# A change to a kernel

A Trainium2 kernel in Tile. Each change is traced through the code before it is run; then its result is given, and at the end why.

## The inputs

From the reference program:

~~~python
kernel_name = 'mk_adj_resnorm_d1_adj_512_9267eb'
def setup_inputs(seed: int = 0):
    np.random.seed(seed)
    _w = jnp.asarray
    def _rec_inputs():
        import jax
        import jax.numpy as jnp
        _gk = jax.random.key(seed)
        x = -0.0002928 + 1 * jax.random.normal(jax.random.fold_in(_gk, 1), (16, 1024, 512), jnp.float32)
        _w = (1.0 + jnp.arange(1024, dtype=jnp.float32)) ** -0.5
        _w = _w / _w.mean()
        _pij = jnp.clip(0.00390625 * _w[:, None] * _w[None, :], 0.0, 1.0)
        _a = jax.random.uniform(jax.random.fold_in(_gk, 2), (1024, 1024)) < _pij
        _af = _a.astype(jnp.float32)
        adj = _af
        return x, adj
    x, adj = _rec_inputs()
    def _L0_gnn_setup():
        import jax, jax.numpy as jnp
        import numpy as np
        B, N, D, H = (4, 2048, 512, 8)
        HD = D // H
        key = jax.random.key(seed)
        ks = jax.random.split(key, 10)
        x = jax.random.normal(ks[0], (B, N, D), dtype=jnp.float32)
        adj = (jax.random.uniform(ks[1], (N, N)) < 0.1).astype(jnp.float32)
        s = 1.0 / np.sqrt(D)
        Wq = jax.random.normal(ks[2], (D, D), dtype=jnp.float32) * s
        Wk = jax.random.normal(ks[3], (D, D), dtype=jnp.float32) * s
        Wv = jax.random.normal(ks[4], (D, D), dtype=jnp.float32) * s
        Wo = jax.random.normal(ks[5], (D, D), dtype=jnp.float32) * s
        bq = jnp.zeros((D,), jnp.float32)
        bk = jnp.zeros((D,), jnp.float32)
        bv = jnp.zeros((D,), jnp.float32)
        bo = jnp.zeros((D,), jnp.float32)
        return {'x': x, 'adj': adj, 'Wq': Wq, 'bq': bq, 'Wk': Wk, 'bk': bk, 'Wv': Wv, 'bv': bv, 'Wo': Wo, 'bo': bo}
    _L0_gnn_all = _L0_gnn_setup()
    _L0_gnn_in = {k: v for k, v in _L0_gnn_all.items() if k in ('Wq', 'bq', 'Wk', 'bk', 'Wv', 'bv', 'Wo', 'bo', )}
    del _L0_gnn_all
    return {
        "x": x,
        "adj": adj,
        "L0_gnn_Wq": _L0_gnn_in["Wq"],
        "L0_gnn_bq": _L0_gnn_in["bq"],
        "L0_gnn_Wk": _L0_gnn_in["Wk"],
        "L0_gnn_bk": _L0_gnn_in["bk"],
        "L0_gnn_Wv": _L0_gnn_in["Wv"],
        "L0_gnn_bv": _L0_gnn_in["bv"],
        "L0_gnn_Wo": _L0_gnn_in["Wo"],
        "L0_gnn_bo": _L0_gnn_in["bo"],
    }
~~~

## The kernel

This version passes the check below.

~~~python
from contextlib import ExitStack
import concourse.bass as bass
import concourse.tile as tile
from concourse import mybir
from concourse.bass import ds, ts
from concourse.masks import make_identity
from concourse._compat import with_exitstack
F32 = mybir.dt.float32
BF16 = mybir.dt.bfloat16
I32 = mybir.dt.int32
AF = mybir.ActivationFunctionType
OP = mybir.AluOpType
AX = mybir.AxisListType
HEADS = 8
EPS = 1e-5
NEG = 1e9
LIMIT = 28.0
OWN = (7, 3, 3, 1, 1, 2, 2, 2)
BLOCKS = (5, 2, 1, 2, 2, 1, 1, 1)
DEGREE = (80, 16, 16, 16, 16, 16, 16, 16)
AHEAD = 8
KG_BUFS, QG_BUFS, QT_BUFS, PV_BUFS = 8, 4, 3, 5
NO_ROW = 65536.0
LAZY = 2
ROWS = 3
EARLY = 10
LEAD_IN = 34
EDGES_FROM = (-33, -20, -16, -12, -8, -4, 1, 6)
PRODUCT = 0.86
SUM = 0.87
TRANSPOSE = 0.44
LEAD_SHARE = 3.45
P = 128
def tile_general(tc, ident, W, wk, wv, bias_qk, bo_bc, x, adj, out):
    nc = tc.nc
    B, N, D = x.shape
    HD = D // HEADS
    NPAIR = D // P
    NT = N // P
    HALF = N // 2
    scale = 1.0 / HD ** 0.5
    with tc.tile_pool(name="gwork", bufs=1) as work, tc.tile_pool(name="gsmall", bufs=2) as small, \
            tc.tile_pool(name="gpsum", bufs=1, space=bass.MemoryType.PSUM) as psum:
        W = dict(W)
        for name, w in (("k", wk), ("v", wv)):
            W[name] = work.tile([P, NPAIR, D], F32, name=f"g_w{name}")
            nc.sync.dma_start(W[name], w.rearrange("(c p) e -> p c e", p=P))
        neg_half = work.tile([P, 1], F32, name="g_neg_half")
        nc.gpsimd.memset(neg_half, -0.5)
        with tc.For_i(0, B, 1) as b:
            xs = work.tile([P, NT, D], F32, name="g_x")
            nc.sync.dma_start(xs, x[ds(b, 1), :, :].rearrange("o (t p) d -> p (o t) d", p=P))
            xT = work.tile([P, NPAIR, N], F32, name="g_xT")
            for c in range(NPAIR):
                p = psum.tile([P, 2, HALF], F32, tag="g_big", name=f"g_pxT_{c}", bufs=3)
                for t in range(NT):
                    nc.tensor.transpose(p[:, t // 4, ts(t % 4, P)], xs[:, t, ts(c, P)], ident)
                nc.vector.tensor_copy(xT[:, c, :], p.rearrange("p a n -> p (a n)"))
            v = work.tile([P, NT, D], F32, name="g_v")
            for t in range(NT):
                p = psum.tile([P, 2, HALF], F32, tag="g_big", name=f"g_pv_{t}", bufs=3)
                for c in range(NPAIR):
                    nc.tensor.matmul(p[:, 0, :], xT[:, c, ts(t, P)], W["v"][:, c, :], start=(c == 0), stop=(c == NPAIR - 1))
                nc.scalar.copy(v[:, t, :], p[:, 0, :])
            oT = work.tile([P, NPAIR, N], F32, name="g_oT")
            for hp in range(NPAIR):
                qk = []
                for i, name in enumerate("qk"):
                    p = psum.tile([P, 2, HALF], F32, tag="g_big", name=f"g_p{name}_{hp}", bufs=3)
                    for c in range(NPAIR):
                        for n in range(2):
                            nc.tensor.matmul(
                                p[:, n, :], W[name][:, c, ts(hp, P)], xT[:, c, ts(n, HALF)],
                                start=(c == 0), stop=(c == NPAIR - 1),
                            )
                    s = work.tile([P, N], F32, tag=f"g_{name}T", name=f"g_{name}T_{hp}")
                    k = i * NPAIR + hp
                    nc.vector.tensor_scalar(
                        s, p.rearrange("p a n -> p (a n)"), bias_qk[:, k:k + 1], scale if i == 0 else 1.0,
                        op0=OP.add, op1=OP.mult,
                    )
                    qk.append(s)
                q, k = qk
                for qt in range(NT):
                    m = work.tile([P, N], F32, tag="g_m", name=f"g_m_{hp}_{qt}", bufs=2)
                    nc.sync.dma_start(m, adj[ds(qt * P, P), :])
                    nc.gpsimd.tensor_scalar(m, m, -1.0, NEG, op0=OP.add, op1=OP.mult)
                    av = psum.tile([P, P], F32, tag="g_av", name=f"g_av_{hp}_{qt}")
                    for h in range(2):
                        sc = psum.tile([P, 2, HALF], F32, tag="g_big", name=f"g_sc_{hp}_{qt}_{h}", bufs=3)
                        for n in range(2):
                            nc.tensor.matmul(
                                sc[:, n, :], q[ts(h, HD), ts(qt, P)], k[ts(h, HD), ts(n, HALF)], start=True, stop=True
                            )
                        e = work.tile([P, N], F32, tag="g_e", name=f"g_e_{hp}_{qt}_{h}", bufs=2)
                        st = small.tile([P, 3], F32, name="g_st")
                        nc.vector.tensor_tensor_reduce(
                            out=e, in0=sc.rearrange("p a n -> p (a n)"), in1=m,
                            scale=-1.0, scalar=3.0e38, op0=OP.add, op1=OP.min, accum_out=st[:, 0:1],
                        )
                        nc.scalar.activation(e, e, AF.Exp, bias=st[:, 0:1], scale=-1.0, accum_out=st[:, 1:2])
                        nc.vector.reciprocal(st[:, 2:3], st[:, 1:2])
                        nc.vector.tensor_scalar(e, e, st[:, 2:3], None, op0=OP.mult)
                        pt = psum.tile([P, 2, HALF], F32, tag="g_big", name=f"g_pt_{hp}_{qt}_{h}", bufs=3)
                        for t in range(NT):
                            nc.tensor.transpose(pt[:, t // 4, ts(t % 4, P)], e[:, ts(t, P)], ident)
                        eT = work.tile([P, NT, P], F32, tag="g_eT", name=f"g_eT_{hp}_{qt}_{h}", bufs=2)
                        nc.scalar.copy(eT.rearrange("p t q -> p (t q)"), pt.rearrange("p a n -> p (a n)"))
                        for t in range(NT):
                            nc.tensor.matmul(
                                av[ts(h, HD), :], v[:, t, ds(hp * P + h * HD, HD)], eT[:, t, :],
                                start=(t == 0), stop=(t == NT - 1),
                            )
                    nc.vector.tensor_copy(oT[:, hp, ts(qt, P)], av)
            for t in range(NT):
                p = psum.tile([P, 2, HALF], F32, tag="g_big", name=f"g_po_{t}", bufs=3)
                for c in range(NPAIR):
                    nc.tensor.matmul(p[:, 0, :], oT[:, c, ts(t, P)], W["o"][:, c, :], start=(c == 0), stop=(c == NPAIR - 1))
                y = xs[:, t, :]
                nc.vector.tensor_tensor(y, p[:, 0, :], y, op=OP.add)
                nc.vector.tensor_tensor(y, y, bo_bc, op=OP.add)
                stats = small.tile([P, nc.vector.BN_STATS_DIM], F32, name="g_stats")
                mv = small.tile([P, nc.vector.BN_AGGR_DIM], F32, name="g_mv")
                nc.vector.bn_stats(stats, y)
                nc.vector.bn_aggr(mv, stats)
                rstd = small.tile([P, 1], F32, name="g_rstd")
                nc.vector.tensor_scalar(rstd, mv[:, 1:2], EPS, None, op0=OP.add)
                nc.gpsimd.tensor_tensor(rstd, rstd, neg_half, op=OP.pow)
                nc.vector.tensor_scalar(y, y, mv[:, 0:1], rstd, op0=OP.subtract, op1=OP.mult)
            nc.sync.dma_start(out[ds(b, 1), :, :].rearrange("o (t p) d -> p (o t) d", p=P), xs)
@with_exitstack
def kernel_body(
    ctx: ExitStack,
    tc: tile.TileContext,
    x: bass.AP,
    adj: bass.AP,
    wq: bass.AP,
    bq: bass.AP,
    wk: bass.AP,
    bk: bass.AP,
    wv: bass.AP,
    bv: bass.AP,
    wo: bass.AP,
    bo: bass.AP,
    out: bass.AP,
):
    nc = tc.nc
    B, N, D = x.shape
    HD = D // HEADS
    NPAIR = D // P
    NT = N // P
    HALF = N // 2
    HD2 = D // 2
    scale = 1.0 / HD ** 0.5
    assert N == 1024 and D == 512 and HD == 64 and max(BLOCKS) <= NT
    NS = sum(BLOCKS)
    NB = NS + sum(OWN)
    first = [sum(BLOCKS[:t]) for t in range(NT)]
    own = [sum(OWN[:t]) for t in range(NT)]
    const = ctx.enter_context(tc.tile_pool(name="const", bufs=1))
    ident = const.tile([P, P], F32, name="ident")
    make_identity(nc, ident)
    W = {}
    for name in "qo":
        W[name] = const.tile([P, NPAIR, D], F32, name=f"w{name}")
    bias_qk = const.tile([P, 2 * NPAIR], F32, name="bias_qk")
    bo_bc = const.tile([P, D], F32, name="bo_bc")
    flag = const.tile([1, 1], I32, name="flag")
    def broadcast(t, v):
        nc.scalar.dma_start(t, bass.AP(tensor=v.tensor, offset=v.offset, ap=[[0, P], [1, D]]))
    def load_w(t, w):
        nc.scalar.dma_start(t, w.rearrange("(c p) e -> p c e", p=P))
    with ExitStack() as main:
        one = main.enter_context(tc.tile_pool(name="one", bufs=1))
        work = main.enter_context(tc.tile_pool(name="work", bufs=1))
        small = main.enter_context(tc.tile_pool(name="small", bufs=4))
        psum = main.enter_context(tc.tile_pool(name="psum", bufs=1, space=bass.MemoryType.PSUM))
        dram = main.enter_context(tc.tile_pool(name="dram", bufs=1, space=bass.MemoryType.DRAM))
        def fill_psum(name):
            return psum.tile([P, HALF], F32, tag="fill", name=name, bufs=4)
        neg_half = one.tile([P, 1], F32, name="neg_half")
        nc.gpsimd.memset(neg_half, -0.5)
        neg_one = one.tile([P, 1], F32, name="neg_one")
        nc.gpsimd.memset(neg_one, -1.0)
        mean = one.tile([P, 1], F32, name="mean")
        nc.gpsimd.memset(mean, 1.0 / N)
        place = one.tile([P, N], F32, name="place")
        nc.gpsimd.iota(place, pattern=[[1, N]], base=1, channel_multiplier=0, allow_small_or_imprecise_dtypes=True)
        placed = one.tile([P, max(BLOCKS)], F32, name="placed")
        nc.gpsimd.iota(placed, pattern=[[P, max(BLOCKS)]], base=1, channel_multiplier=1, allow_small_or_imprecise_dtypes=True)
        query = one.tile([P, NT], F32, name="query")
        nc.gpsimd.iota(query, pattern=[[P, NT]], base=0, channel_multiplier=1, allow_small_or_imprecise_dtypes=True)
        before = one.tile([P, P], F32, name="before")
        bq_bc = one.tile([P, D], F32, name="bq_bc")
        bk_norm = one.tile([P, 1], F32, name="bk_norm")
        B11, B21, B22, T1, T2, T3, T4 = (
            one.tile([P, 2, D], F32, name=name) for name in ("b11", "b21", "b22", "t1", "t2", "t3", "t4")
        )
        B12 = [None]
        sums = one.tile([P, NS, P], F32, name="sums")
        key_row = one.tile([P, NB], I32, name="key_row")
        query_row = one.tile([P, NS], I32, name="query_row")
        absent = one.tile([P, NB - NS], F32, name="absent")
        check = one.tile([P, 2 * NT], F32, name="check")
        gmax = one.tile([P, 2 * B], F32, name="gmax")
        kv_rows = [dram.tile([N + 1, 2 * D], F32, name=f"kv_rows_{i}") for i in range(ROWS)]
        q_rows = [dram.tile([N, D], F32, name=f"q_rows_{i}") for i in range(ROWS)]
        zero = work.tile([1, D], F32, tag="q", name="zero", bufs=2)
        nc.gpsimd.memset(zero, 0.0)
        bias_rows = one.tile([2 * NPAIR, P], F32, name="bias_rows")
        bv_rows = one.tile([NPAIR, P], F32, name="bv_rows")
        def loads():
            load_w(W["q"], wq)
            broadcast(bq_bc, bq)
            nc.vector.tensor_scalar(bq_bc, bq_bc, scale, None, op0=OP.mult)
            yield
            B12[0] = work.tile([P, 2, D], F32, tag="kv", name="b12", bufs=5)
            load_w(B11, wk[0:HD2, :])
            load_w(B21, wk[HD2:D, :])
            load_w(B12[0], wv[0:HD2, :])
            load_w(B22, wv[HD2:D, :])
            for _ in range(3):
                yield
            load_w(W["o"], wo)
            for i in range(ROWS):
                nc.scalar.dma_start(kv_rows[i][N:N + 1, 0:D], zero)
            nc.vector.tensor_scalar(before, place[:, 0:P], -1.0, query[:, 0:1], op0=OP.add, op1=OP.is_gt)
            yield
            nc.vector.tensor_tensor(T1, B12[0], B11, op=OP.subtract)
            yield
            nc.vector.tensor_tensor(T2, B22, T1, op=OP.subtract)
            yield
            nc.vector.tensor_tensor(T3, B22, B12[0], op=OP.subtract)
            nc.vector.tensor_tensor(T4, B21, T2, op=OP.subtract)
            yield
            broadcast(bo_bc, bo)
            nc.scalar.dma_start(bias_rows[0:NPAIR, :], bq.rearrange("(c p) -> c p", p=P))
            nc.scalar.dma_start(bias_rows[NPAIR:, :], bk.rearrange("(c p) -> c p", p=P))
            nc.scalar.dma_start(bv_rows, bv.rearrange("(c p) -> c p", p=P))
        def bias_setup():
            bk_bc = work.tile([P, D], F32, tag="y", name="bk_bc", bufs=4)
            broadcast(bk_bc, bk)
            yield
            n8 = small.tile([P, HEADS], F32, name="bk_norms")
            nc.vector.tensor_tensor(bk_bc, bk_bc, bk_bc, op=OP.mult)
            nc.vector.tensor_reduce(n8, bk_bc.rearrange("p (h d) -> p h d", d=HD), axis=AX.X, op=OP.add)
            nc.vector.tensor_reduce(bk_norm, n8, axis=AX.X, op=OP.max)
            yield
            pb = fill_psum("pb")
            nc.tensor.transpose(pb[:, 0:2 * NPAIR], bias_rows, ident[:2 * NPAIR, :2 * NPAIR])
            nc.tensor.transpose(pb[:, 2 * NPAIR:3 * NPAIR], bv_rows, ident[:NPAIR, :NPAIR])
            yield
            nc.vector.tensor_copy(bias_qk, pb[:, 0:2 * NPAIR])
            bv_col = one.tile([P, NPAIR], F32, name="bv_col")
            nc.vector.tensor_copy(bv_col, pb[:, 2 * NPAIR:3 * NPAIR])
            bvb = work.tile([P, NPAIR, P], F32, tag="y", name="bvb", bufs=4)
            nc.vector.tensor_copy(bvb, bv_col[:, :, None].to_broadcast([P, NPAIR, P]))
            yield
            pb = fill_psum("pb3")
            for c in range(NPAIR):
                nc.tensor.matmul(pb, bvb[:, c, :], W["o"][:, c, :], start=(c == 0), stop=(c == NPAIR - 1))
            yield
            nc.vector.tensor_tensor(bo_bc, pb, bo_bc, op=OP.add)
        now, plan, rest, urgent = [0], {}, {}, []
        def later(k, fn):
            plan.setdefault(now[0] + k, []).append(fn)
        def later_last(k, fn):
            rest.setdefault(now[0] + k, []).append(fn)
        def edges(t):
            nb, J, K = BLOCKS[t], DEGREE[t], OWN[t]
            a = work.tile([P, N], F32, tag="kv", name=f"a_{t}", bufs=5)
            nc.sync.dma_start(a, adj[ds(t * P, P), :])
            for _ in range(3):
                yield
            v = work.tile([P, N], F32, tag="kv", name=f"codes_{t}", bufs=5)
            nc.gpsimd.tensor_tensor(v, a, place[:, 0:N], op=OP.mult)
            st = small.tile([P, 4], F32, name="est")
            deg, end, lim, off = (st[:, i:i + 1] for i in range(4))
            kl = small.tile([P, J + 2], F32, tag=f"kl{J}", name=f"kl_{t}", bufs=2)
            kr = small.tile([P, max(OWN)], F32, tag="kr", name=f"kr_{t}", bufs=2)
            yield
            nc.scalar.activation(a, a, AF.Copy, accum_out=deg)
            nc.scalar.activation(a, a, AF.Square, bias=neg_one, scale=2.0)
            nc.scalar.activation(a, a, AF.Square, bias=neg_one, accum_out=check[:, t:t + 1])
            yield
            for r in range(J // 8):
                nc.vector.max(out=kl[:, ts(r, 8)], in_=v)
                if r < J // 8 - 1:
                    nc.vector.scalar_tensor_tensor(
                        v, v, kl[:, r * 8 + 7:r * 8 + 8], v, op0=OP.is_lt, op1=OP.mult
                    )
                    yield
            nc.vector.tensor_scalar(off, kl[:, 0:1], 0.0, N + 1.0, op0=OP.is_le, op1=OP.mult)
            nc.vector.tensor_tensor(kl[:, 0:1], kl[:, 0:1], off, op=OP.add)
            rows, missing = kr[:, 0:K], absent[:, own[t]:own[t] + K]
            nc.vector.tensor_scalar(rows, kl[:, 0:K], -1.0, float(N), op0=OP.add, op1=OP.min)
            nc.vector.tensor_scalar(missing, rows, 0.0, None, op0=OP.is_lt)
            yield
            nc.vector.scalar_tensor_tensor(
                key_row[:, NS + own[t]:NS + own[t] + K], missing, NO_ROW, rows, op0=OP.mult, op1=OP.max
            )
            nc.vector.tensor_scalar(missing, missing, -NEG, None, op0=OP.mult)
            nc.vector.tensor_scalar(deg, deg, -float(K), 0.0, op0=OP.add, op1=OP.max)
            yield
            po = fill_psum(f"poff_{t}")
            nc.tensor.matmul(po[:, 0:1], before, deg, start=True, stop=True)
            yield
            nc.vector.tensor_copy(off, po[:, 0:1])
            nc.vector.tensor_scalar(kl[:, J:J + 1], po[:, 0:1], -float(K), None, op0=OP.add)
            nc.vector.tensor_copy(kl[:, J + 1:J + 2], query[:, t:t + 1])
            nc.vector.tensor_tensor(end, off, deg, op=OP.add)
            nc.vector.tensor_scalar(lim, end, -float(nb * P), 0.0, op0=OP.add, op1=OP.max)
            nc.vector.scalar_tensor_tensor(
                check[:, NT + t:NT + t + 1], deg, float(K - J), lim, op0=OP.add, op1=OP.max
            )
            of = work.tile([P, max(BLOCKS) * P], F32, tag="of", name=f"of_{t}", bufs=1)
            o, span = of[:, 0:nb * P], place[:, 0:nb * P]
            nc.vector.tensor_scalar(o, span, off, None, op0=OP.is_gt)
            nc.vector.scalar_tensor_tensor(o, span, end, o, op0=OP.is_le, op1=OP.mult)
            yield
            step = min(nb, HALF // (J + 2))
            assert step * J <= D
            for i0 in range(0, nb, step):
                n = min(step, nb - i0)
                g0 = first[t] + i0
                pg = fill_psum(f"pe_{t}_{i0}")
                g = pg[:, 0:n * (J + 2)].rearrange("p (n j) -> p n j", n=n)
                for i in range(n):
                    nc.tensor.matmul(g[:, i, :], of[:, ts(i0 + i, P)], kl, start=True, stop=True)
                yield
                e = small.tile([P, 2, n], F32, tag=f"ee{n}", name=f"ee_{t}_{i0}", bufs=2)
                m = work.tile([P, D], F32, tag="qk", name=f"em_{t}_{i0}", bufs=2)[:, 0:n * J].rearrange("p (n j) -> p n j", n=n)
                nc.vector.tensor_tensor(e[:, 0, :], placed[:, i0:i0 + n], g[:, :, J], op=OP.subtract)
                nc.vector.tensor_tensor(
                    m, place[:, None, 0:J].to_broadcast([P, n, J]), e[:, 0, :, None].to_broadcast([P, n, J]),
                    op=OP.is_equal,
                )
                nc.vector.tensor_tensor(m, g[:, :, 0:J], m, op=OP.mult)
                nc.vector.tensor_reduce(e[:, 1, :], m, axis=AX.X, op=OP.add)
                nc.vector.tensor_scalar(e[:, 1, :], e[:, 1, :], -1.0, None, op0=OP.add)
                nc.vector.tensor_scalar(e[:, 0, :], e[:, 1, :], 0.0, NO_ROW, op0=OP.is_lt, op1=OP.mult)
                nc.vector.tensor_tensor(key_row[:, g0:g0 + n], e[:, 1, :], e[:, 0, :], op=OP.max)
                nc.vector.tensor_copy(query_row[:, g0:g0 + n], g[:, :, J + 1])
            for i0 in range(0, nb, 4):
                n = min(4, nb - i0)
                pt = fill_psum(f"pof_{t}_{i0}")
                for i in range(n):
                    nc.tensor.transpose(pt[:, ts(i, P)], of[:, ts(i0 + i, P)], ident)
                yield
                nc.scalar.copy(
                    sums[:, first[t] + i0:first[t] + i0 + n, :], pt[:, 0:n * P].rearrange("p (n q) -> p n q", n=n)
                )
        X, XT, SX, KV, VSUM, NRM, Y, OT, PS = {}, {}, {}, {}, {}, {}, {}, {}, {}
        set_up = {}
        def load_x(b, t):
            if b < B:
                X[b, t] = work.tile([P, D], F32, tag="x", name=f"x_{b}_{t}", bufs=3)
                nc.sync.dma_start(X[b, t], x[b, ds(t * P, P), :])
        def transpose_x(b, t):
            def pe():
                xs = X.pop((b, t))
                p = fill_psum(f"pxT_{b}_{t}")
                for c in range(NPAIR):
                    nc.tensor.transpose(p[:, ts(c, P)], xs[:, ts(c, P)], ident)
                def out():
                    XT[b, t] = work.tile([P, D], F32, tag="xT", name=f"xT_{b}_{t}", bufs=4)
                    nc.scalar.copy(XT[b, t], p)
                    n = b * NT + t + 3
                    load_x(n // NT, n % NT)
                    if t % 2 and (b, t) != (0, 1):
                        later(1, combine)
                def combine():
                    s = [work.tile([P, HD2], F32, tag=f"s{i}", name=f"s{i}_{b}_{t}", bufs=1 + i // 4) for i in (1, 2, 3, 4)]
                    x0, x1 = XT[b, t - 1], XT[b, t]
                    nc.vector.tensor_tensor(s[0], x1[:, 0:HD2], x1[:, HD2:D], op=OP.add)
                    nc.vector.tensor_tensor(s[2], x0[:, 0:HD2], x1[:, 0:HD2], op=OP.subtract)
                    nc.vector.tensor_tensor(s[1], s[0], x0[:, 0:HD2], op=OP.subtract)
                    nc.vector.tensor_tensor(s[3], x0[:, HD2:D], s[1], op=OP.subtract)
                    SX[b, t // 2] = s
                later(1, out)
            return [(TRANSPOSE, pe, None)]
        def product(name, lhs, w, out):
            def unit(c):
                if c == 0:
                    PS[name] = fill_psum(name)
                p = PS[name]
                nc.tensor.matmul(p, lhs()[:, ts(c, P)], w[:, c, :], start=(c == 0), stop=(c == NPAIR - 1))
                if c == NPAIR - 1:
                    del PS[name]
                    later(1, lambda: out(p))
            return [(PRODUCT, lambda c=c: unit(c), None) for c in range(NPAIR)]
        def norm(b, t, i, s):
            if t == 0 and i == 0:
                NRM[b] = work.tile([P, 2, NT, HEADS], F32, tag="nrm", name=f"nrm_{b}", bufs=2)
            for h in range(HEADS):
                sq = work.tile([P, HD], F32, tag="sq", name=f"sq_{b}_{t}_{i}_{h}", bufs=2)
                nc.scalar.activation(sq, s[:, ts(h, HD)], AF.Square, accum_out=NRM[b][:, i, t, h:h + 1])
        def pair(b, j):
            tt = 2 * j, 2 * j + 1
            R = {}
            def new_kv(i):
                KV[b, tt[i]] = work.tile([P, 2 * D], F32, tag="kv", name=f"kv_{b}_{tt[i]}", bufs=5)
                return KV[b, tt[i]]
            def out_q(i, p):
                assert gathered[0] >= NB * (b - ROWS + 1)
                q = work.tile([P, D], F32, tag="q", name=f"q_{b}_{tt[i]}", bufs=2)
                nc.vector.scalar_tensor_tensor(q, p, scale, bq_bc, op0=OP.mult, op1=OP.add)
                nc.sync.dma_start(q_rows[b % ROWS][ds(tt[i] * P, P), :], q)
                later_last(1, lambda: norm(b, tt[i], 0, q))
            def out_k(i, p):
                kv = new_kv(i)
                nc.scalar.copy(kv[:, 0:D], p)
                later_last(1, lambda: norm(b, tt[i], 1, kv[:, 0:D]))
            def out_v(i, p):
                nc.scalar.copy(KV[b, tt[i]][:, D:], p)
                send(i)
            def send(i):
                kv = KV[b, tt[i]]
                nc.sync.dma_start(kv_rows[b % ROWS][ds(tt[i] * P, P), :], kv)
                R["sent"] = R.get("sent", 0) + 1
                if R["sent"] == 2:
                    later(1, add_v)
                    if j == NT // 2 - 1:
                        later(2, lambda: urgent.append(mean_pe))
            def add_v():
                kv = [KV.pop((b, t))[:, D:] for t in tt]
                if j == 0:
                    VSUM[b] = work.tile([P, D], F32, tag="vsum", name=f"vsum_{b}", bufs=1)
                    nc.vector.tensor_tensor(VSUM[b], kv[0], kv[1], op=OP.add)
                else:
                    for v in kv:
                        nc.vector.tensor_tensor(VSUM[b], VSUM[b], v, op=OP.add)
            def mean_pe():
                p = fill_psum(f"pm_{b}")
                nc.tensor.matmul(p[0:1, :], mean, VSUM.pop(b), start=True, stop=True)
                def out():
                    m = work.tile([1, D], F32, tag="q", name=f"mean_{b}", bufs=2)
                    nc.scalar.copy(m, p[0:1, :])
                    nc.sync.dma_start(kv_rows[b % ROWS][N:N + 1, D:], m)
                    set_up[b] = True
                    nrm = NRM.pop(b)
                    for i in range(2):
                        nc.vector.tensor_reduce(
                            gmax[:, i * B + b:i * B + b + 1], nrm[:, i, :, :], axis=AX.XY, op=OP.max
                        )
                later(1, out)
            def lhs(i):
                return lambda: XT[b, tt[i]]
            q0, q1 = (product(f"pq_{b}_{tt[i]}", lhs(i), W["q"], lambda p, i=i: out_q(i, p)) for i in range(2))
            n = b * NT + 2 * j + 2
            xt = [u for t in (n, n + 1) if t < B * NT for u in transpose_x(t // NT, t % NT)]
            if (b, j) == (0, 0):
                def plain(i, name, top, bottom, out):
                    def unit(c):
                        if c == 0:
                            PS[name] = fill_psum(name)
                        w = top() if c < 2 else bottom
                        nc.tensor.matmul(PS[name], XT[b, tt[i]][:, ts(c, P)], w[:, c % 2, :], start=(c == 0), stop=(c == 3))
                        if c == 3:
                            p = PS.pop(name)
                            later(1, lambda: out(i, p))
                    return [(PRODUCT, lambda c=c: unit(c), None) for c in range(NPAIR)]
                units = q0 + q1 + xt
                for i in range(2):
                    units += plain(i, f"pk_{i}", lambda: B11, B21, out_k)
                for i in range(2):
                    units += plain(i, f"pv_{i}", lambda: B12[0], B22, out_v)
                return units
            def a(i, h):
                return XT[b, tt[i]][:, ts(h, HD2)]
            def unit(bank, left, right, first, after, need):
                def pe():
                    if first:
                        R[bank] = fill_psum(f"p{bank}_{b}_{j}") if bank[0] == "p" else psum.tile(
                            [P, HALF], F32, tag=bank, name=f"{bank}_{b}_{j}", bufs=1
                        )
                    l = left()
                    for c in range(2):
                        nc.tensor.matmul(
                            R[bank], l[:, ts(c, P)], right[:, c, :], start=(first and c == 0), stop=(c == 1),
                            skip_group_check=True,
                        )
                    later(1, after)
                return [(2 * PRODUCT, pe, lambda: (need is None or need in R) and (b, j) in SX)]
            def temp(name):
                R[name] = work.tile([P, D], F32, tag=name, name=f"{name}_{b}_{j}", bufs=1)
                return R[name]
            def out_e():
                nc.scalar.copy(temp("e"), R["x"])
            def out_w():
                nc.vector.tensor_tensor(temp("w"), R["p6"], R["e"], op=OP.add)
            def out_g():
                nc.vector.tensor_tensor(temp("g"), R["p7"], R["w"], op=OP.add)
            def out_k1():
                kv = KV[b, tt[1]]
                nc.vector.tensor_tensor(kv[:, 0:D], R["p4"], R["g"], op=OP.add)
                send(1)
                later_last(1, lambda: norm(b, tt[1], 1, kv[:, 0:D]))
            def out_v1():
                nc.vector.tensor_tensor(new_kv(1)[:, D:], R["z"], R["g"], op=OP.add)
                R["v1"] = True
            def out_v0():
                nc.vector.tensor_tensor(KV[b, tt[0]][:, D:], R["z"], R["w"], op=OP.add)
                send(0)
            def s(i):
                return lambda: SX[b, j][i - 1]
            units = []
            units += unit("x", lambda: a(0, 0), B11, True, out_e, None)
            units += unit("p6", s(2), T2, True, out_w, None)
            units += q0
            units += unit("x", lambda: a(0, 1), B21, False, lambda: out_k(0, R["x"]), "e")
            units += unit("p7", s(3), T3, True, out_g, None)
            units += xt
            units += unit("z", s(1), T1, True, out_v1, None)
            units += q1
            units += unit("p4", lambda: a(1, 1), T4, True, out_k1, None)
            units += unit("z", s(4), B22, False, out_v0, "v1")
            return units
        loaded = {}
        def load_y(b, t):
            Y[b, t] = work.tile([P, D], F32, tag="y", name=f"y_{b}_{t}", bufs=4)
            loaded[b, t] = now[0]
            nc.sync.dma_start(Y[b, t], x[b, ds(t * P, P), :])
            later(2, lambda: nc.gpsimd.tensor_tensor(Y[b, t], Y[b, t], bo_bc, op=OP.add))
        def finish(b, t):
            def out(p):
                OT.pop((b, t))
                y = Y[b, t]
                st = small.tile([P, 5], F32, name="stats", bufs=6)
                nc.vector.scalar_tensor_tensor(y, p, 1.0, y, op0=OP.mult, op1=OP.add, accum_out=st[:, 0:1])
                def centre():
                    nc.vector.tensor_scalar(st[:, 1:2], st[:, 0:1], -1.0 / D, None, op0=OP.mult)
                def spread():
                    sq = work.tile([P, D], F32, tag="ysq", name=f"ysq_{b}_{t}", bufs=1)
                    nc.scalar.activation(sq, y, AF.Square, bias=st[:, 1:2], accum_out=st[:, 2:3])
                def root():
                    nc.gpsimd.tensor_scalar(st[:, 2:3], st[:, 2:3], 1.0 / D, EPS, op0=OP.mult, op1=OP.add)
                    nc.gpsimd.tensor_tensor(st[:, 3:4], st[:, 2:3], neg_half, op=OP.pow)
                    nc.gpsimd.tensor_tensor(st[:, 4:5], st[:, 3:4], st[:, 1:2], op=OP.mult)
                def norm_out():
                    nc.scalar.activation(y, y, AF.Identity, bias=st[:, 4:5], scale=st[:, 3:4])
                    nc.sync.dma_start(out_ap[b, ds(t * P, P), :], y)
                    del Y[b, t]
                later(1, centre)
                later_last(1, spread)
                later(2, root)
                later_last(4, norm_out)
            out_ap = out_dram
            return product(f"po_{b}_{t}", lambda: OT[b, t], W["o"], out)
        KG, QG, PV, PSUM, QT = {}, {}, {}, {}, {}
        blocks = [(b, t, i) for b in range(B) for t in range(NT) for i in range(OWN[t] + BLOCKS[t])]
        def gather(n):
            b, t, i = blocks[n]
            if i == 0:
                QT[b, t] = work.tile([P, D], F32, tag="qt", name=f"qt_{b}_{t}", bufs=QT_BUFS)
                nc.sync.dma_start(QT[b, t], q_rows[b % ROWS][ds(t * P, P), :])
            if i < OWN[t]:
                g = NS + own[t] + i
            else:
                g = first[t] + i - OWN[t]
                QG[n] = work.tile([P, D], F32, tag="qg", name=f"qg_{n}", bufs=QG_BUFS)
                nc.gpsimd.indirect_dma_start(
                    out=QG[n], out_offset=None, in_=q_rows[b % ROWS],
                    in_offset=bass.IndirectOffsetOnAxis(ap=query_row[:, g:g + 1], axis=0),
                )
            KG[n] = work.tile([P, 2 * D], F32, tag="kvg", name=f"kvg_{n}", bufs=KG_BUFS)
            nc.gpsimd.indirect_dma_start(
                out=KG[n], out_offset=None, in_=kv_rows[b % ROWS],
                in_offset=bass.IndirectOffsetOnAxis(ap=key_row[:, g:g + 1], axis=0),
                bounds_check=N, oob_is_err=False,
            )
        S = {}
        QK = {}
        def products(n):
            b, t, i = blocks[n]
            if i < OWN[t]:
                q = QT[b, t] if i < OWN[t] - 1 else QT.pop((b, t))
            else:
                q = QG.pop(n)
            QK[n] = work.tile([P, D], F32, tag="qk", name=f"qk_{n}", bufs=2)
            nc.vector.tensor_tensor(QK[n], q, KG[n][:, 0:D], op=OP.mult)
        def scores(n):
            S[n] = small.tile([P, HEADS], F32, tag="s", name=f"s_{n}", bufs=4)
            nc.vector.tensor_reduce(S[n], QK.pop(n).rearrange("p (h d) -> p h d", d=HD), axis=AX.X, op=OP.add)
        def exponentials(n):
            b, t, i = blocks[n]
            if i == 0:
                PV[n] = work.tile([P, D + HEADS], F32, tag="pv0", name=f"pv_{n}", bufs=2)
            else:
                PV[n] = work.tile([P, D + HEADS], F32, tag="pv", name=f"pv_{n}", bufs=PV_BUFS)
            bias = absent[:, own[t] + i:own[t] + i + 1] if i < OWN[t] else 0.0
            nc.scalar.activation(PV[n][:, D:], S.pop(n), AF.Exp, bias=bias)
        def by_act(n):
            b, t, i = blocks[n]
            return 0 < i < OWN[t] or ((b == B - 1 or i >= OWN[t]) and n % 2 == 0)
        def weigh(n):
            v, pv = KG.pop(n), PV[n]
            if by_act(n):
                for h in range(HEADS):
                    nc.scalar.activation(
                        pv[:, ts(h, HD)], v[:, ds(D + h * HD, HD)], AF.Copy, scale=pv[:, D + h:D + h + 1]
                    )
                return
            nc.vector.tensor_tensor(
                pv[:, 0:D].rearrange("p (h d) -> p h d", d=HD),
                v[:, D:].rearrange("p (h d) -> p h d", d=HD),
                pv[:, D:, None].to_broadcast([P, HEADS, HD]), op=OP.mult,
            )
        def add_own(n):
            b, t, i = blocks[n]
            pv = PV.pop(n)
            if i == 0:
                PV[b, t] = pv
            else:
                nc.vector.tensor_tensor(PV[b, t], PV[b, t], pv, op=OP.add)
        def add_up(n):
            b, t, i = blocks[n]
            i -= OWN[t]
            if i == 0:
                PSUM[b, t] = psum.tile([P, 2, HALF], F32, tag="sum", name=f"sum_{b}_{t}", bufs=1)
            m, pv = sums[:, first[t] + i, :], PV.pop(n)
            kw = dict(start=(i == 0), stop=(i == BLOCKS[t] - 1))
            nc.tensor.matmul(PSUM[b, t][:, 0, 0:HD2], m, pv[:, 0:HD2], **kw)
            nc.tensor.matmul(PSUM[b, t][:, 1, 0:HD2 + HEADS], m, pv[:, HD2:], **kw)
        def normalise(b, t):
            s, pv = PSUM.pop((b, t)), PV.pop((b, t))
            o = work.tile([P, D], F32, tag="o", name=f"o_{b}_{t}", bufs=2)
            r = small.tile([P, HEADS], F32, tag="rden", name=f"rden_{b}_{t}", bufs=2)
            nc.vector.tensor_tensor(r, s[:, 1, HD2:HD2 + HEADS], pv[:, D:], op=OP.add)
            nc.vector.tensor_tensor(
                o.rearrange("p (a d) -> p a d", a=2), s[:, :, 0:HD2], pv[:, 0:D].rearrange("p (a d) -> p a d", a=2),
                op=OP.add,
            )
            nc.vector.reciprocal(r, r)
            o8 = o.rearrange("p (h d) -> p h d", d=HD)
            nc.vector.tensor_tensor(o8, o8, r[:, :, None].to_broadcast([P, HEADS, HD]), op=OP.mult)
            def transpose():
                p = fill_psum(f"poT_{b}_{t}")
                for c in range(NPAIR):
                    nc.tensor.transpose(p[:, ts(c, P)], o[:, ts(c, P)], ident)
                def out():
                    OT[b, t] = work.tile([P, D], F32, tag="oT", name=f"oT_{b}_{t}", bufs=LAZY + 2)
                    nc.scalar.copy(OT[b, t], p)
                    later(1, lambda: done.append((b, t)))
                later(1, out)
            later(1, lambda: urgent.append(transpose))
        def guard():
            g = small.tile([P, 4], F32, name="g")
            for i in range(2):
                nc.vector.tensor_reduce(g[:, i:i + 1], gmax[:, ts(i, B)], axis=AX.X, op=OP.max)
            nc.vector.tensor_reduce(g[:, 2:3], check, axis=AX.X, op=OP.max)
            nc.vector.tensor_copy(g[:, 3:4], bk_norm)
            yield
            pg = fill_psum("pgt")
            nc.tensor.transpose(pg[0:4, 0:P], g, ident)
            yield
            m = small.tile([4, 1], F32, name="gm")
            nc.vector.tensor_reduce(m, pg[0:4, 0:P], axis=AX.X, op=OP.max)
            yield
            pg = fill_psum("pgt2")
            nc.tensor.transpose(pg[0:1, 0:4], m, ident[0:4, 0:4])
            yield
            r = small.tile([1, 8], F32, name="r")
            nc.vector.tensor_copy(r[:, 0:4], pg[0:1, 0:4])
            yield
            half = neg_half[0:1, 0:1]
            for i in (0, 1, 3):
                nc.gpsimd.tensor_scalar(r[:, i:i + 1], r[:, i:i + 1], 1e-30, None, op0=OP.max)
                nc.gpsimd.tensor_tensor(r[:, 4 + i:5 + i], r[:, i:i + 1], half, op=OP.pow)
                nc.gpsimd.tensor_tensor(r[:, i:i + 1], r[:, i:i + 1], r[:, 4 + i:5 + i], op=OP.mult)
            yield
            nc.vector.tensor_tensor(r[:, 4:5], r[:, 1:2], r[:, 3:4], op=OP.add)
            nc.vector.tensor_tensor(r[:, 4:5], r[:, 4:5], r[:, 0:1], op=OP.mult)
            nc.vector.tensor_scalar(r[:, 4:5], r[:, 4:5], LIMIT, None, op0=OP.is_le)
            nc.vector.tensor_scalar(r[:, 5:6], r[:, 2:3], 0.0, None, op0=OP.is_le)
            nc.vector.tensor_tensor(r[:, 6:7], r[:, 4:5], r[:, 5:6], op=OP.mult)
            nc.vector.tensor_scalar(flag, r[:, 6:7], -1.0, 1.0, op0=OP.mult, op1=OP.add)
        out_dram = out
        done, gathered = [], [0]
        for i in range(KG_BUFS):
            nc.gpsimd.memset(work.tile([P, 2 * D], F32, tag="kvg", name=f"kvg_first_{i}", bufs=KG_BUFS), 0.0)
        total = len(blocks)
        prep = {}
        for t in range(NT):
            prep.setdefault(EDGES_FROM[t], []).append(edges(t))
        prep.setdefault(12 - LEAD_IN, []).append(bias_setup())
        preps = [loads()]
        prep.setdefault((B - 1) * NB, []).append(guard())
        with tc.manual_schedule():
            fronts = transpose_x(0, 0) + transpose_x(0, 1)
            for b in range(B):
                for j in range(NT // 2):
                    fronts += pair(b, j)
            fronts_time = sum(u[0] for u in fronts)
            batch_time = fronts_time / B
            finishing, last_finish = [], -LEAD_IN
            credit = 0.0
            for t in range(3):
                load_x(0, t)
            n = -LEAD_IN
            while n < total or plan or rest or urgent or done or finishing:
                now[0] = n
                if n < 0:
                    share = LEAD_SHARE if n > -LEAD_IN else TRANSPOSE * 1.5
                elif n % NB == 0:
                    left = sum(u[0] for u in fronts)
                    goal = fronts_time - (n // NB + 2 + EARLY / NB) * batch_time
                    share = (max(0.0, left - goal) + NT * NPAIR * PRODUCT + NS * SUM) / NB
                if 0 <= n + 3 < total:
                    exponentials(n + 3)
                if 0 <= n + 4 < total:
                    products(n + 4)
                while gathered[0] < min(n + AHEAD + 1, total) and blocks[gathered[0]][0] in set_up:
                    gather(gathered[0])
                    gathered[0] += 1
                if 0 <= n + 1 < total and not by_act(n + 1):
                    weigh(n + 1)
                if 0 <= n < total and blocks[n][2] < OWN[blocks[n][1]]:
                    add_own(n)
                if 0 <= n + 4 < total:
                    scores(n + 4)
                if 1 <= n <= total and (n == total or blocks[n][2] == 0):
                    normalise(*blocks[n - 1][:2])
                for fn in plan.pop(n, ()):
                    fn()
                if 0 <= n + 2 < total and by_act(n + 2):
                    weigh(n + 2)
                for fn in rest.pop(n, ()):
                    fn()
                credit += share
                if 0 <= n < total and blocks[n][2] >= OWN[blocks[n][1]]:
                    add_up(n)
                    credit -= SUM
                for tile_done in done[:2 if not fronts else 1 if len(done) >= LAZY else 0]:
                    if tile_done not in Y:
                        load_y(*tile_done)
                first_unit = True
                while credit > 0 or urgent:
                    if urgent and not (first_unit and fronts):
                        urgent.pop(0)()
                        continue
                    if not finishing and len(done) > (LAZY if fronts else 0) and n > loaded.get(done[0], n) and n > last_finish + 1:
                        finishing = finish(*done.pop(0))
                        last_finish = n
                    units = finishing or fronts
                    if not units:
                        if urgent:
                            urgent.pop(0)()
                            continue
                        break
                    cost, fn, ready = units[0]
                    if ready and not ready():
                        if urgent:
                            urgent.pop(0)()
                            continue
                        break
                    del units[0]
                    fn()
                    credit -= cost
                    first_unit = False
                credit = min(credit, share)
                preps += prep.pop(n, [])
                preps = [g for g in preps if next(g, True) is None]
                n += 1
    word = nc.values_load(
        flag[0:1, 0:1], min_val=0, max_val=1, skip_runtime_bounds_check_because="the guard writes 0 or 1"
    )
    with tc.If(word > 0):
        tile_general(tc, ident, W, wk, wv, bias_qk, bo_bc, x, adj, out)
_INS = ['x', 'adj', 'L0_gnn_Wq', 'L0_gnn_bq', 'L0_gnn_Wk', 'L0_gnn_bk', 'L0_gnn_Wv', 'L0_gnn_bv', 'L0_gnn_Wo', 'L0_gnn_bo']
_OUTS = [((16, 1024, 512), 'float32')]
def kernel(**inputs):
    import numpy as _np
    import concourse.bacc as _bacc
    import concourse.tile as _tile
    from concourse import mybir as _mybir
    from concourse.bass_utils import run_bass_kernel_spmd as _run
    nc = _bacc.Bacc("TRN2", target_bir_lowering=False, num_devices=1)
    arrays, args = {}, []
    for name in _INS:
        a = _np.ascontiguousarray(inputs[name])
        arrays[f"in_{name}_dram"] = a
        args.append(nc.dram_tensor(f"in_{name}_dram", a.shape, _mybir.dt.from_np(a.dtype), kind="ExternalInput").ap())
    for i, (shape, dtype) in enumerate(_OUTS):
        dt = _mybir.dt.from_np(_np.dtype(dtype))
        args.append(nc.dram_tensor(f"out_{i}_dram", shape, dt, kind="ExternalOutput").ap())
    with _tile.TileContext(nc) as tc:
        kernel_body(tc, *args)
    r = _run(nc, [arrays], core_ids=[0])
    got = tuple(r.results[0][f"out_{i}_dram"] for i in range(len(_OUTS)))
    return got[0]
~~~

## The check

Each version is built for the chip and then run in the instruction-level simulator with its race detector on. The run must end, and the outputs must be finite and agree with the reference within bounds. A version can fail by a data race, a semaphore race, a deadlock, NaN or inf, wrong values, a read of memory that it has not written, or a refusal by the build. The simulator fills memory that was never written with NaN and refuses most reads of bytes that still belong to an earlier tile. Tile gives a tile its slot at its first write; tiles of one tag take their slots in the order in which the code first writes them, while other ready work may be reordered; a deadlock over slots is found when the kernel is built. The race detector takes semaphore waits and drains, with what follows from them, as order. Queue order serves between TensorE's matmuls and transposes, except in the row-tile case below; on another engine it does not order a compute instruction's write after an earlier compute instruction's read, whatever the distance. It also counts as data races, when nothing orders them, two engines on one PSUM bank and 32-partition quadrant, reads included; two matmuls from different row tiles of one tiling mode into one bank and quadrant; and two Pool instructions in which different Q7 cores both read or both write the same 16 partitions, the cores being counted from each operand's start partition. A wait on an engine's compute instruction covers its earlier compute instructions. Most reads of SBUF or PSUM bytes last written under another tensor's name are refused, padding included.

## Change 1, to the kernel above

~~~diff
--- before.py
+++ after.py
@@ -23,9 +23,9 @@
 NO_ROW = 65536.0
 LAZY = 2
 ROWS = 3
-EARLY = 10
+EARLY = 11
 LEAD_IN = 34
-EDGES_FROM = (-33, -20, -16, -12, -8, -4, 1, 6)
+EDGES_FROM = (-33, -26, -22, -17, -12, -7, -2, 4)
 PRODUCT = 0.86
 SUM = 0.87
 TRANSPOSE = 0.44
@@ -592,7 +592,7 @@
             nc.scalar.activation(PV[n][:, D:], S.pop(n), AF.Exp, bias=bias)
         def by_act(n):
             b, t, i = blocks[n]
-            return 0 < i < OWN[t] or ((b == B - 1 or i >= OWN[t]) and n % 2 == 0)
+            return 0 < i < OWN[t] or ((b in (0, B - 1) or i >= OWN[t]) and n % 2 == 0)
         def weigh(n):
             v, pv = KG.pop(n), PV[n]
             if by_act(n):
@@ -644,6 +644,8 @@
                     later(1, lambda: done.append((b, t)))
                 later(1, out)
             later(1, lambda: urgent.append(transpose))
+            if not fronts:
+                coming.append((b, t))
         def guard():
             g = small.tile([P, 4], F32, name="g")
             for i in range(2):
@@ -676,7 +678,7 @@
             nc.vector.tensor_tensor(r[:, 6:7], r[:, 4:5], r[:, 5:6], op=OP.mult)
             nc.vector.tensor_scalar(flag, r[:, 6:7], -1.0, 1.0, op0=OP.mult, op1=OP.add)
         out_dram = out
-        done, gathered = [], [0]
+        done, coming, gathered, fronts = [], [], [0], []
         for i in range(KG_BUFS):
             nc.gpsimd.memset(work.tile([P, 2 * D], F32, tag="kvg", name=f"kvg_first_{i}", bufs=KG_BUFS), 0.0)
         total = len(blocks)
@@ -687,7 +689,7 @@
         preps = [loads()]
         prep.setdefault((B - 1) * NB, []).append(guard())
         with tc.manual_schedule():
-            fronts = transpose_x(0, 0) + transpose_x(0, 1)
+            fronts += transpose_x(0, 0) + transpose_x(0, 1)
             for b in range(B):
                 for j in range(NT // 2):
                     fronts += pair(b, j)
@@ -731,9 +733,10 @@
                 if 0 <= n < total and blocks[n][2] >= OWN[blocks[n][1]]:
                     add_up(n)
                     credit -= SUM
-                for tile_done in done[:2 if not fronts else 1 if len(done) >= LAZY else 0]:
-                    if tile_done not in Y:
+                for tile_done in done[:0 if fronts and len(done) < LAZY else 1 if fronts else 2] + coming:
+                    if tile_done not in loaded and len(Y) < 4:
                         load_y(*tile_done)
+                coming[:] = [t for t in coming if t not in loaded]
                 first_unit = True
                 while credit > 0 or urgent:
                     if urgent and not (first_unit and fronts):
~~~

### Trace

1. The diff, hunk by hunk.
 - Constants: `EARLY` goes from 10 to 11, which changes `goal` and so the pace of `fronts`. `EDGES_FROM` becomes (-33, -26, -22, -17, -12, -7, -2, 4), which moves seven `edges(t)` generators earlier. These touch tags `kv` (5), `of` (1), `kl16` (2), `kr` (2), `qk` (2) and PSUM tag `fill` (4).
 - `by_act`: batch 0 joins batch B-1, so the first own blocks (`i` = 0) of batch 0 with n even go to ScalarE too. It touches `PV` and `KG` (tags `pv0`, `kvg`).
 - `normalise`: appends to `coming` when `fronts` is empty.
 - `coming` and `fronts` are created earlier, as empty lists.
 - `fronts +=` replaces the assignment.
 - The `load_y` loop: walks a slice of `done` plus `coming`, guarded by `loaded` and `len(Y) < 4`; it touches tag `y` (4).

2. `EARLY`. `goal = fronts_time - (n // NB + 2 + EARLY / NB) * batch_time` falls by batch_time/NB, with NB = 15 + 21 = 36. Fronts run one thirty-sixth of a batch further ahead. `out_q` asserts `gathered[0] >= NB * (b - ROWS + 1)`, so about two batches of lead are permitted while the target is about 1.3 batches at the start of a batch and 2.3 at its end, in queued work. Could the assert fire? Near the end of batch m the fronts stand at about m + 2 + 11/36, so they are writing batch m+2, which needs `gathered >= 36(m+1)`. The batch m+2 units begin near block 36m + 25, where gathered is about 36m + 25 + 9 = 36m + 34; the first `out_q` comes a few units later, after `unit x`, `p6` and four q0 units. The margin is a block or two and cannot be fixed exactly by hand. It stays open as a possibility.

3. `EDGES_FROM`, one generator step per loop pass. `preps` is walked in list order, so `edges(0)` steps before `edges(1)` within each n. For a start n0: the `adj` load at n0, three bare yields up to n0+2, `codes` at n0+3, ScalarE checks at n0+4, then the rounds `for r in range(J // 8)`, with a yield after every round but the last.
 - J = 80 (t = 0): rounds at n0+5 to n0+14; `key_row` at n0+15; `po` matmul at n0+16; `of` written at n0+17; `pe` matmul at n0+18; the `e`/`m` work and the first `pof` transposes at n0+19; copy and second `pof` at n0+20; last copy at n0+21.
 - J = 16: rounds at n0+5 and n0+6; `key_row` n0+7; `po` n0+8; `of` written n0+9; `pe` n0+10; `pof` n0+11; copy n0+12.

4. Real numbers for the `of` tag, declared `bufs=1`.
 - Before: t = 0 from -33 writes `of_0` at -16 and reads it last at -13. t = 1 from -20 writes `of_1` at -11. t = 2 from -16 writes at -7, after the last read of `of_1` at -9. The lifetimes do not meet.
 - After: t = 0 is unchanged, written at -16, read at -15, -14 and -13. t = 1 from -26 writes `of_1` at -17, reads it by `pe_1` at -16 and by `pof_1` at -15.
 - So `of_1` takes the only slot at n = -17, and `of_0` is first written at n = -16, one pass before the last reader of `of_1` is issued.

5. Question: can the work be ordered so that `of_1` is released before `of_0` is written? The release of `of_1` needs all its accessors, the last being `nc.tensor.transpose(pt[:, ts(i, P)], of[:, ts(i0 + i, P)], ident)` into `pof_1_0` at n = -15. If DVE holds at the `of_0` write (`nc.vector.tensor_scalar(o, span, off, None, op0=OP.is_gt)`), other ready work could still move ahead. The test is whether `pof_1_0` can move ahead.
 - `pof_1_0` is a `fill` tile. At n = -15, `edges(0)` steps first and creates `pe_0_0`, also a `fill` tile, whose first write is `nc.tensor.matmul(g[:, i, :], of[:, ts(i0 + i, P)], kl, ...)` with `of_0` as operand.
 - Tiles of one tag are first written in code order: `pe_0_0` precedes `pof_1_0`.
 - Hence `pof_1_0` waits for `pe_0_0`; `pe_0_0` waits for the write of `of_0`; `of_0` waits for the slot of `of_1`; that slot waits for `pof_1_0`. The ring closes with no dependence on timing. PE program order, which the kernel's `with tc.manual_schedule()` keeps, gives the same ring.

6. Could the J = 80 count be off by enough to open the ring? `J // 8` is 10 rounds with 9 yields; with 4 passes before the ScalarE yield (n0 to n0+3) the first round falls at n0+5. For t = 0 to write `of_0` after `pof_1` it would have to slip by a pass, and to escape the other way it would have to come before `of_1` with all its reads through n0+20 done. Both generators share the code up to the round loop, so only the difference counts: 8 extra rounds against a start 7 passes earlier, so `of_0` lands exactly one pass after `of_1`. The `of_1` span is two passes after its write. The count holds.

7. Other `of` neighbours. t = 2 from -22 writes `of_2` at -13; the second `pof_0` transposes at -13 come from `edges(0)`, earlier in the list, so that order closes. t = 3 from -17 writes at -8, after `of_2` is read last at -11. Later starts are five or six passes apart and close.

8. Tag `kv` briefly: `codes_0` lives from -30 to -19, and at -23 `a_1` and `codes_1` are both live beside it. With `b12` and front tiles the five slots come under pressure; the exact peak depends on front credits and is not needed.

9. `by_act` for batch 0: with n even, `weigh` runs two passes ahead after `exponentials` at n+3, so `PV[n][:, D:]` is already written by the previous pass. The ScalarE operands are SBUF tiles with a [P,1] scale. Legal.

10. The `load_y` hunk: `loaded` is set in `load_y`, so a tile is not loaded twice, and `len(Y) < 4` limits live `y` tiles to the four slots. `coming` drops loaded tiles. `fronts` is one list mutated by `del units[0]`, so the closure in `normalise` sees its current state. These close.

11. Weighing: the `of` and `fill` ring in step 5 is certain on every schedule that keeps the tag order, and is met at build time, before any value is computed. The `out_q` margin and `kv` pressure are only possible. The forecast is a slot deadlock found when the kernel is built.

Verdict before the run: it deadlocks (chance of passing: 5 in 100).

### Result

The version deadlocked.

~~~text
DeadlockException: Deadlock detected!
Tile of_0_678 (needed by I-679, InstTensorScalarPtr from kernel.py::318) is waiting for a slot of tag 'of' of pool 'work' (bufs=1); all of that tag's slots are held by of_1_646.
If the tiles on a line above must be live at the same time, raise bufs= for their tag or give some of them another tag.
  line 790, in kernel: with _tile.TileContext(nc) as tc:
~~~

## Trying a fix

Step 5 found it: of_0_678, first written by I-679, waits for the only slot of tag 'of' (bufs=1), which of_1_646 holds until its transposes. The new -26 in `EDGES_FROM` sets it off. A separate tag for the narrower tiles costs less space than bufs=2.

~~~diff
--- before.py
+++ after.py
@@ -314,5 +314,6 @@
                 check[:, NT + t:NT + t + 1], deg, float(K - J), lim, op0=OP.add, op1=OP.max
             )
-            of = work.tile([P, max(BLOCKS) * P], F32, tag="of", name=f"of_{t}", bufs=1)
+            wide = max(BLOCKS) if t == 0 else max(BLOCKS[1:])
+            of = work.tile([P, wide * P], F32, tag="of" if t == 0 else "of_narrow", name=f"of_{t}", bufs=1)
             o, span = of[:, 0:nb * P], place[:, 0:nb * P]
             nc.vector.tensor_scalar(o, span, off, None, op0=OP.is_gt)
~~~

Only `of_0` uses 'of' now. Tiles of 'of_narrow' are written at -17, -13, -8, -3, 2, 7 and 13, each after the previous last read. The new tag adds 1024 bytes per partition; about 2300 of 208 KiB seem free, while bufs=2 would need 2560. Tag `kv` peaks at five. Tag `fill` sometimes waits on later but independent copies. The message's exit from `TileContext` suggests that the `out_q` assert held. A fault hidden behind the deadlock remains possible. Chance of passing: 83 in 100.

The patched version passed the check.

The run confirms that a second tag suffices for the check; the patched version was not run on a chip. The patch cures the fault: `of_0` no longer shares a slot, and all starts of the change stay. It gives up 1024 bytes per partition by the tile shapes; the total of free space was only estimated. `of_narrow` still has one slot, so closer starts among tiles 1 to 7 would need a new count.

## Why change 1 failed

A tag's single slot goes to the tile first written, and first writes of one tag keep code order. With `bufs=1` each tile's last read must therefore be free to run before the next tile's first write; here the order of tag `fill` forbids it. The old starts protected these lines: `of_1` was written at -11, after `of_0`'s last read at -13.

On a chip. The build stops while the instructions are being ordered, so no program exists and nothing reaches a chip.

The trace in hindsight. The forecast was right. Steps 4 and 5 decided it, and their counts recount correctly.

Step 2 is false in "needs `gathered >= 36(m+1)`": with `b` = m+2 and `ROWS` = 3, `NB * (b - ROWS + 1)` is 36m. Its "margin is a block or two" is therefore about 34 blocks, against its own 36m + 34. That assert runs while the kernel is traced, before the deadlock was raised at the `TileContext` line, so it did not fire; the patched version keeps `EARLY = 11` and passed. Step 2's lead of "2.3 at its end" is counted from the batch's start; from the block reached by then, the target is again about 1.3.

Step 6 is off in saying that `of_0` need only "slip by a pass" to be written after `pof_1`. One pass puts it at -15, where `edges(0)` still steps before `edges(1)`, so in code order two are needed. The forecast does not rest on it.

Step 8 left the `kv` pressure uncounted. The patched version keeps every start of the change and passed, so five slots suffice there.

To carry over. When start offsets of interleaved generators that share the slots of one tag are moved, count each one's passes to its first write and last read separately, since a longer loop (`DEGREE` 80 against 16) can let a later starter take the slot first. A tile that comes while every slot is held only waits, unless the uses that would free a slot must follow work on that tile; then the build deadlocks.
